# A change to a kernel

A Trainium2 kernel in raw Bass. Each change is traced through the code before it is run; then its result is given, and at the end why.

## The inputs

From the reference program:

~~~python
kernel_name = 'mk_decoder_preln_d2_seqx_r8_c05b1f'
~~~

The reference program's inputs, by name, type and shape:

~~~text
x: float32 [4, 256, 256]
ctx_512: float32 [4, 256, 64]
L0_attn_log_decay: float32 [16]
L0_attn_Wq: float32 [256, 256]
L0_attn_Wk: float32 [256, 256]
L0_attn_Wv: float32 [256, 256]
L0_attn_Wo: float32 [256, 256]
L0_attn_Wg1: float32 [256, 16]
L0_attn_Wg2: float32 [16, 256]
L0_attn_norm_w: float32 [256]
L0_xattn_W: float32 [1, 128]
L0_xattn_b: float32 [1]
L0_ffn_gate_w: float32 [16, 256]
L0_ffn_w1: float32 [16, 352, 256]
L0_ffn_w2: float32 [16, 256, 176]
L0_ffn_shared_w1: float32 [704, 256]
L0_ffn_shared_w2: float32 [256, 352]
L1_attn_wq: float32 [256, 256]
L1_attn_wk: float32 [256, 256]
L1_attn_wv: float32 [256, 256]
L1_attn_wo: float32 [256, 256]
L1_xattn_Wq: float32 [2048, 256]
L1_xattn_w_kc_q: float32 [16, 128, 192]
L1_xattn_w_kc_kv: float32 [16, 128, 64]
L1_xattn_W_qr: float32 [16, 192, 64]
L1_xattn_W_kr: float32 [16, 64, 64]
L1_xattn_Wo: float32 [256, 2048]
L1_ffn_gate_w: float32 [16, 256]
L1_ffn_w13: float32 [16, 352, 256]
L1_ffn_w2: float32 [16, 256, 176]
L1_ffn_sw13: float32 [704, 256]
L1_ffn_sw2: float32 [256, 352]
~~~

## The kernel

This version passes the check below. Parts that the changes do not touch are left out, as marked.

~~~python
from contextlib import ExitStack
import numpy as np
import concourse.bass as bass
from concourse import mybir
F32 = mybir.dt.float32
F32R = mybir.dt.float32r
BF16 = mybir.dt.bfloat16
ALU = mybir.AluOpType
ACT = mybir.ActivationFunctionType
AX = mybir.AxisListType.X
P = 128
D = 256
NB, SEQ = 4, 256
TILES = NB * SEQ // P
KD = D // P
HEADS, HD = 16, 16
EPS = 1e-5
NEG = -1e30
HALF = 512
E, TOP_K, INNER, SHARED = 16, 6, 176, 352
CHUNKS = -(-(E * INNER + SHARED) // P)
PACK = 4 * 128 + 256 + 128
RING = 5
XH, XK, XQ, XR, XC = 16, 128, 192, 64, 64
GROUPS = XH // 4
LO = XQ // 2
def pack_layout():
    at, n = {}, 0
    for name, width in (("wq", 4 * D), ("kcq", 4 * XQ), ("qrT", 2 * 4 * LO), ("krT", 4 * XC), ("kckv", 4 * XC), ("woT", 4 * D)):
        at[name] = (n, n + width)
        n += width
    return at, n
XP, XPACK = pack_layout()
def cx_layout():
    at, n = {}, 0
    for name, width in (("cosq", 3 * 2 * SEQ), ("sinq", 3 * 2 * SEQ), ("coskv", SEQ), ("sinkv", SEQ), ("gmask", 6), ("slot2", 2)):
        at[name] = (n, n + width)
        n += width
    return at, n
CX, CX_W = cx_layout()
STAGES = 6
def const_layout():
    at, n = {}, 0
    for name, width in (("ident", 128), ("dist", SEQ), ("causal", SEQ), ("neg_qs", 128),
                        ("even", 1), ("odd", 1), ("even_s", 1), ("odd_s", 1), ("block_ones", 128), ("pick16", 128), ("ones", 128),
                        ("cos", SEQ), ("sin", SEQ)):
        at[name] = (n, n + width)
        n += width
    return at, n
CONST, CONST_W = const_layout()
def build(nc, d, out, stages):
    with ExitStack() as ctx:
        def sb(name, shape, dt=F32, c=ctx):
            return c.enter_context(nc.sbuf_tensor(name, shape, dt))
        def sem(name):
            return ctx.enter_context(nc.semaphore(name))
        ps = ctx.enter_context(nc.psum_tensor("ps", [P, 8, 512], F32))
        X = sb("X", [P, TILES, D])
# ... lines 59 to 67 left out
        def k(name):
            a, b = CONST[name]
            return cst[:, a:b]
# ... lines 71 to 85 left out
        with phase:
# ... lines 87 to 94 left out
            rrec = sb("rrec", [P, 2, 512], c=phase)
            on = sb("on", [P, 4, SEQ], c=phase)
            with ExitStack() as layer0:
                DT = sb("DT", [P, HEADS, SEQ], c=layer0)
# ... lines 99 to 107 left out
        with phase:
# ... lines 109 to 118 left out
            CT = sb("CT", [64, 2, HALF], F32R, c=phase)
# ... lines 120 to 134 left out
        with phase:
            Aw = sb("Aw", [P, GROUPS, KD, 2, 4 * LO], c=phase)
            Gm = sb("Gm", [P, GROUPS, 2, 4, 128], c=phase)
            MM = sb("MM", [P, GROUPS, 2, D], c=phase)
# ... lines 139 to 153 left out
        def kx(name):
            a, b = CX[name]
            return cx[:, a:b]
# ... lines 157 to 159 left out
        x_done = sem("x_done")
# ... lines 161 to 170 left out
        pe_o, og_ready, sq_ready, pe_ss, rms_ready, rec_ready, on_ready, pe_out = map(
            sem, ("pe_o", "og_ready", "sq_ready", "pe_ss", "rms_ready", "rec_ready", "on_ready", "pe_out"))
# ... lines 173 to 192 left out
        N_FV = 24
        HALVES = 2 * NB
        SLOTS = 6
        FIRST = (4, 4)
        TURN = (4, 3)
        def score_bank(l, n):
            return FIRST[l] + n % TURN[l]
        def value_bank(l, b, m):
            return m if l else 2 * (b % 2) + m
        def out_bank(l, b):
            return 7 if l else 2 * (b % 2) + 1
        UNITS = NB * GROUPS
        def blocks(eng):
            with eng.Fori(0, CHUNKS // RING - 1) as i:
                yield i, False
            yield CHUNKS // RING - 1, True
        @block.sync
        def _(sp):
# ... lines 211 to 224 left out
            for l in range(2):
# ... lines 226 to 228 left out
                W = d[f"ffn{l}"]
                sp.wait_ge(x_done, 8 * stage)
                sp.dma_start(gwr[:, :, :], d[f"gate{l}"]).then_inc(f_gw, 16)
                for c in range(RING):
# ... lines 233 to 238 left out
                if l == 0 and stages >= 5:
                    sp.wait_ge(x_done, 8 * 3)
                    for hg in range(2):
                        sp.dma_start(wx[:, hg, :], d["wx"][hg, :, :]).then_inc(wx_in[hg], 16)
                    sp.wait_ge(x_done, 8 * 4)
                    sp.dma_start(kvc[:, :, :, :], d["kvc"]).then_inc(kvc_in, 16)
                    sp.dma_start(cx[:, :], d["cx"]).then_inc(cx_in, 16)
# ... lines 246 to 249 left out
            for b in range(NB):
                sp.wait_ge(x_done, 8 * (stages - 1) + 2 * b + 2)
                sp.dma_start(of[:, 2 * b:2 * b + 2, :], X[:, 2 * b:2 * b + 2, :]).then_inc(out_done, 16)
            sp.wait_ge(out_done, 16 * NB)
        @block.vector
        def _(v):
            def norm(n, b):
                norm_statistics(n, b)
                normalise(n, b)
            def norm_statistics(n, b):
                for t in (2 * b, 2 * b + 1):
                    if n == 0:
                        v.wait_ge(x_loaded[b], 16)
                    else:
                        v.wait_ge(x_done, 8 * (n - 1) + t + 1)
                    v.bn_stats(stats[:, t, :], X[:, t, :]).then_inc(norm_stats, 1)
                for t in (2 * b, 2 * b + 1):
                    v.wait_ge(norm_stats, 8 * n + t + 1)
                    v.bn_aggr(mv[:, t, :], stats[:, t, :]).then_inc(norm_var, 1)
            def normalise(n, b):
                two = slice(2 * b, 2 * b + 2)
                v.wait_ge(norm_sd, NB * n + b + 1)
                v.reciprocal(rstd[:, two], sd[:, two]).then_inc(norm_rstd, 1)
                v.wait_ge(norm_rstd, NB * n + b + 1)
                for t in (2 * b, 2 * b + 1):
                    v.tensor_scalar(xn[:, t, :], X[:, t, :], mv[:, t, 0:1], rstd[:, t:t + 1],
                                    ALU.subtract, ALU.mult).then_inc(norm_done, 1)
            def flat(x):
                return x.rearrange("p m s -> p (m s)")
            def project0(b):
                v.wait_ge(sig_done, 3 * b + 1)
                v.tensor_tensor(flat(qT[:, b]), ps[:, 0, :], sg[:, 0, :], ALU.mult).then_inc(q_ready, 1)
                v.wait_ge(sig_done, 3 * b + 2)
                v.scalar_tensor_tensor(flat(kE[:, b]), ps[:, 1, :], k("even"), sg[:, 1, :], ALU.mult, ALU.mult).then_inc(k_ready, 1)
                v.scalar_tensor_tensor(flat(kO[:, b]), ps[:, 1, :], k("odd"), sg[:, 1, :], ALU.mult, ALU.mult).then_inc(k_ready, 1)
                v.wait_ge(sig_done, 3 * b + 3)
                if b == 0:
                    v.wait_ge(pad_ready, 1)
                for st in range(2):
                    v.tensor_tensor(vpad[:, 2 * b + st, :, 0:HD], ps[:, 2, 256 * st:256 * st + 256].rearrange("p (h e) -> p h e", h=HEADS),
                                    sg[:, 2, 256 * st:256 * st + 256].rearrange("p (h e) -> p h e", h=HEADS), ALU.mult).then_inc(v_ready, 1)
            def project1(b):
                for j, tab in enumerate(("cos", "sin", "cos", "sin")):
                    v.wait_ge(pe_f, 4 * b + j + 1)
                    if b >= 1:
                        v.wait_ge(q_ready if j < 2 else k_sum, 4 + b if j < 2 else b)
                    v.tensor_tensor(sg[:, j, :].rearrange("p (m s) -> p m s", m=2), ps[:, j, :].rearrange("p (m s) -> p m s", m=2),
                                    k(tab).unsqueeze(1).to_broadcast([P, 2, SEQ]), ALU.mult).then_inc(rope_done, 1)
            def recip(l, b, m):
                if l == 1:
                    v.wait_ge(pe_ss, HALVES + 2 * b + m + 1)
                    v.reciprocal(rrec[:, m, :], ps[:, m, :]).then_inc(rec_ready, 1)
            def scaled(l, b, m):
                v.wait_ge(rec_ready, HALVES * l + 2 * b + m + 1)
                if b >= 1:
                    v.wait_ge(pe_out, NB * l + b)
                for e in range(2):
                    c = slice(256 * e, 256 * e + 256)
                    if l == 0:
                        v.scalar_tensor_tensor(on[:, 2 * m + e, :], og[:, m, c], normw[:, 2 * m + e:2 * m + e + 1], rrec[:, m, c],
                                               ALU.mult, ALU.mult).then_inc(on_ready, 1)
                    else:
                        v.tensor_tensor(on[:, 2 * m + e, :], og[:, m, c], rrec[:, m, c], ALU.mult).then_inc(on_ready, 1)
            def add_out(l, b):
                v.wait_ge(pe_out, NB * l + b + 1)
                for t in range(2):
                    v.tensor_tensor(X[:, 2 * b + t, :], X[:, 2 * b + t, :], ps[:, out_bank(l, b), 256 * t:256 * t + 256], ALU.add).then_inc(x_done, 1)
            def decayed(u, j):
                n = SLOTS * u + j
                v.wait_ge(pe_s, n + 1)
                bank = ps[:, score_bank(0, n), :]
                if j < 4:
                    h = 8 * (j // 2) + 2 * (2 * (u % 2) + j % 2)
                    v.tensor_tensor(P0[:, u % 2, j, :, :], bank.rearrange("p (e q) -> p e q", e=2), DT[:, h:h + 2, :], ALU.mult).then_inc(p_done, 1)
                else:
                    h = 2 * (2 * (u % 2) + j - 4)
                    v.tensor_tensor(P1[:, u % 2, j - 4::2, :, :], bank.rearrange("p (m e q) -> p m e q", m=2, e=2),
                                    DT[:, :, 0:128].rearrange("p (m h) q -> p m h q", m=2)[:, :, h:h + 2, :], ALU.mult).then_inc(p_done, 1)
            def row_max(u, j):
                n = SLOTS * u + j
                v.wait_ge(pe_s, SLOTS * HALVES + n + 1)
                bank = ps[:, score_bank(1, n), :]
                if j < 2:
                    v.tensor_reduce(nm[:, u % 2, 0, j::2, :], bank.rearrange("p (m e s) -> p m e s", m=2, e=2), AX, ALU.max, negate=True).then_inc(max_done, 1)
                else:
                    v.tensor_reduce(nm[:, u % 2, 1, j - 2, :], bank.rearrange("p (e s) -> p e s", e=2), AX, ALU.max, negate=True).then_inc(max_done, 1)
            def copy_transposed(u, g):
                n = 4 * u + g
                v.wait_ge(pe_ta, n + 1)
                v.tensor_copy(P0[:, u % 2, g, :, :].rearrange("p e q -> p (e q)"), ps[:, 2 + n % 2, :]).then_inc(ta_copied, 1)
            def attention0():
# ... lines 341 to 343 left out
                for u in range(HALVES + 2):
                    b = u // 2 - 1
                    for j in range(SLOTS):
                        if u < HALVES:
                            decayed(u, j)
                        if b < 0:
                            continue
                        if u % 2 == 0 and j in (2, 3):
                            m = j - 2
                            v.wait_ge(pe_o, 2 * b + 2)
                            v.wait_ge(gate_ready, NB)
                            v.tensor_tensor(og[:, m, :], ps[:, value_bank(0, b, m), :], sgate[:, b, m, :], ALU.mult).then_inc(og_ready, 1)
                        if (u % 2, j) == (0, 5):
                            recip(0, b, 0)
                        if (u % 2, j) == (1, 0):
                            scaled(0, b, 0)
                        if (u % 2, j) == (1, 1):
                            recip(0, b, 1)
                        if (u % 2, j) == (1, 2):
                            scaled(0, b, 1)
                        if (u % 2, j) == (1, 5):
                            add_out(0, b)
                            norm_statistics(1, b)
                        if b >= 1 and (u % 2, j) == (0, 1):
                            normalise(1, b - 1)
                normalise(1, NB - 1)
            def attention1():
                for b in range(NB):
                    project1(b)
                for u in range(HALVES + 3):
                    for j in range(SLOTS):
                        if u < HALVES:
                            row_max(u, j)
                        if j < 4 and 1 <= u <= HALVES:
                            copy_transposed(u - 1, j)
                        b = (u - 3) // 2
                        if u >= 3 and u % 2:
                            if j in (1, 3):
                                recip(1, b, j // 2)
                            if j in (2, 4):
                                scaled(1, b, j // 2 - 1)
                        if u >= 4 and (u % 2, j) == (0, 0):
                            add_out(1, b)
                            norm_statistics(4, b)
                        if u >= 4 and (u % 2, j) == (0, 3):
                            normalise(4, b)
            def experts(l):
                for kk in range(KD):
                    for hf in range(2):
                        n = 2 * kk + hf
                        v.wait_ge(f_hi, 4 * l + n + 1)
                        v.tensor_tensor(xTl[:, kk, hf, :], ps[:, n, :], xTh[:, kk, hf, :].bitcast(F32), ALU.subtract).then_inc(f_lo, 1)
                v.wait_ge(f_gwh, l + 1)
                v.tensor_tensor(gwl[:, :, :], gwr[:, :, :], gwh[:, :, :].bitcast(F32), ALU.subtract).then_inc(f_gwl, 1)
                for c in range(2):
                    split_lo(l, c, c)
                v.wait_ge(f_lg, l + 1)
                lg = ps[:, 6, 0:TILES * E].rearrange("p (t e) -> p t e", t=TILES)
# ... lines 402 to 409 left out
                v.wait_ge(f_v, base + 4)
                v.reciprocal(den[:, 1, :], den[:, 0, :]).then_inc(f_v, 1)
                v.wait_ge(f_v, base + 5)
                v.tensor_tensor(prob[:, :, 0:E], ex[:, :, :], den[:, 1, :].unsqueeze(2).to_broadcast([P, TILES, E]), ALU.mult).then_inc(f_v, 1)
# ... lines 414 to 424 left out
                if l == 1:
# ... lines 426 to 428 left out
                    v.wait_ge(f_v, base + 26)
                    v.reciprocal(den[:, 1, :], den[:, 0, :]).then_inc(f_v, 1)
                    v.wait_ge(f_v, base + 27)
                    v.tensor_tensor(comb[:, :, 0:E], comb[:, :, 0:E], den[:, 1, :].unsqueeze(2).to_broadcast([P, TILES, E]), ALU.mult).then_inc(f_v, 1)
# ... lines 433 to 449 left out
                for t in range(TILES):
                    v.wait_ge(f_yt, 4 * l + t // 2 + 1)
                    v.tensor_tensor(X[:, t, :], X[:, t, :], ps[:, 7 - t // 2, 256 * (t % 2):256 * (t % 2) + 256], ALU.add).then_inc(x_done, 1)
                    if l == 0 and t % 2:
                        norm_statistics(3, t // 2)
# ... lines 455 to 458 left out
            def split_lo(l, c, slot):
                v.wait_ge(w_hi[l], c + 1)
                v.tensor_tensor(wlo[:, slot, :], raw[:, slot, 0:PACK - 128], whi[:, slot, 0:PACK - 128].bitcast(F32), ALU.subtract).then_inc(w_lo[l], 1)
            def cross():
                v.wait_ge(x_done, 8 * 4)
                v.memset(Gm[:, :, :, :, :], 0.0).then_inc(x_zero, 1)
                v.memset(nmq[:, :, :, :], 0.0).then_inc(x_zero, 1)
# ... lines 466 to 486 left out
                def rope(w, j):
                    n = 3 * w + j
                    v.wait_ge(x_q, n + 1)
                    if w >= 1:
                        v.wait_ge(x_qr, 2 * (n - 3) + 2)
                    v.tensor_tensor(r1[:, j, :], ps[:, n % 2, :], kx("cosq")[:, 512 * j:512 * j + 512], ALU.mult).then_inc(x_r, 1)
                    v.tensor_tensor(r2[:, j, :], ps[:, n % 2, :], kx("sinq")[:, 512 * j:512 * j + 512], ALU.mult).then_inc(x_r, 1)
                def row_max(w, n):
                    v.wait_ge(x_m, 4 * w + n + 1)
                    v.tensor_reduce(nmq[:, n // 2, n % 2, 0:2], ps[:, 3 + n % 2, :].rearrange("p (e s) -> p e s", e=2),
                                    AX, ALU.max, negate=True).then_inc(x_max, 1)
                def contexts(w):
                    for ab in range(2):
                        mine, other = slice(64 * ab, 64 * ab + 64), slice(64 - 64 * ab, 128 - 64 * ab)
                        v.wait_ge(x_c, 2 * w + ab + 1)
                        v.reciprocal(recx[mine, :], ps[other, 5 + ab, :]).then_inc(x_rec, 1)
                        v.wait_ge(x_rec, 2 * w + ab + 1)
                        if w >= 1:
                            v.wait_ge(x_o, w)
                        v.tensor_tensor(ctxS[mine, :, :].rearrange("p e s -> p (e s)"), ps[mine, 5 + ab, :], recx[mine, :], ALU.mult).then_inc(x_ctx, 1)
                def add_output(b):
                    v.wait_ge(x_o, GROUPS * (b + 1))
                    for t in range(2):
                        v.tensor_tensor(X[:, 2 * b + t, :], X[:, 2 * b + t, :], ps[:, 7, 256 * t:256 * t + 256], ALU.add).then_inc(x_done, 1)
                    norm_statistics(5, b)
                for j in range(3):
# ... lines 513 to 544 left out
            if stages >= 2:
                for t in range(TILES):
# ... lines 547 to 549 left out
                    v.wait_ge(norm_done, 8 + t + 1)
                    v.scalar_tensor_tensor(X[:, t, :], xn[:, t, :], 1.0 - 0.6, X[:, t, :], ALU.mult, ALU.add).then_inc(x_done, 1)
                    if t % 2:
                        norm_statistics(2, t // 2)
# ... lines 554 to 564 left out
        def _(a):
            def norm(n, b):
                if n == 0 and b == 0:
                    a.wait_ge(eps_ready, 1)
                a.wait_ge(norm_var, 8 * n + 2 * b + 2)
                a.activation(sd[:, 2 * b:2 * b + 2], mv[:, 2 * b:2 * b + 2, 1], ACT.Sqrt, bias=epsc[:, 0:1]).then_inc(norm_sd, 1)
            def decay(heads):
                for h in heads:
                    a.activation(DT[:, h, :], k("dist"), ACT.Exp, scale=ld_bc[:, h:h + 1]).then_inc(dt_exp, 1)
            def transposed_tokens(i, b):
                a.wait_ge(pe_xt, i + 1)
                a.activation(xT4[:, :, b, :], ps[:, 7, :].rearrange("p (k s) -> p k s", k=KD), ACT.Copy).then_inc(xt_ready, 1)
            def attention0():
# ... lines 578 to 594 left out
                for b in range(NB):
# ... lines 596 to 598 left out
                    for m in range(2):
                        a.wait_ge(pe_ss, 2 * b + m + 1)
                        a.activation(rms[:, m, :], ps[:, value_bank(0, b, m), :], ACT.Ln, bias=epsc[:, 0:1], scale=1.0 / HD).then_inc(rms_ready, 1)
                    for m in range(2):
                        a.wait_ge(rms_ready, 2 * b + m + 1)
                        a.activation(rrec[:, m, :], rms[:, m, :], ACT.Exp, scale=-0.5).then_inc(rec_ready, 1)
                    norm(1, b)
            def gate(b):
                a.wait_ge(pe_gate, b + 1)
                a.activation(sgate[:, b, :, :], ps[:, 5:7, :], ACT.Sigmoid).then_inc(gate_ready, 1)
            def attention1():
                transposed_tokens(NB, 0)
                for b in range(NB):
                    if b + 1 < NB:
                        transposed_tokens(NB + b + 1, b + 1)
                    if b == 0:
                        a.wait_ge(pad_ready, 3)
                    a.wait_ge(pe_v, NB + b + 1)
                    for st in range(2):
                        a.activation(vpad[:, 2 * b + st, :, 0:HD], ps[:, 6, 256 * st:256 * st + 256].rearrange("p (h e) -> p h e", h=HEADS),
                                     ACT.Copy).then_inc(v_ready, 1)
                for u in range(HALVES + 3):
                    for j in range(SLOTS):
                        if u < HALVES:
                            probabilities(u, j)
                        if j == 0 and u >= 3 and u % 2:
                            for m in range(2):
                                a.wait_ge(pe_o, HALVES + u - 1)
                                a.activation(og[:, m, :], ps[:, value_bank(1, 0, m), :], ACT.Copy).then_inc(og_ready, 1)
                        if j in (1, 3) and 1 <= u <= HALVES:
                            n = 2 * (u - 1) + j // 2
                            a.wait_ge(pe_tb, n + 1)
                            g = 2 * (j // 2)
                            a.activation(P1[:, (u - 1) % 2, g:g + 2, :, :].rearrange("p g e q -> p (g e q)"), ps[:, 7, :], ACT.Copy).then_inc(tb_copied, 1)
                        if u >= 4 and (u % 2, j) == (0, 2):
                            norm(4, (u - 4) // 2)
            def probabilities(u, j):
                n = SLOTS * u + j
                bank = ps[:, score_bank(1, n), :]
                a.wait_ge(max_done, n + 1)
                if j < 2:
                    heads = [(Q0[:, u % 2, 2 * m + j, e, :], bank[:, 256 * m + 128 * e:256 * m + 128 * e + 128], nm[:, u % 2, 0, 2 * m + j, e:e + 1])
                             for m in range(2) for e in range(2)]
                else:
                    heads = [(Q1[:, u % 2, j - 2, e, :], bank[:, 256 * e:256 * e + 256], nm[:, u % 2, 1, j - 2, e:e + 1]) for e in range(2)]
                for dst, src, neg_max in heads:
                    last = a.activation(dst, src, ACT.Exp, bias=neg_max)
                last.then_inc(p_done, 1)
            def split_hi(l, c, slot, turn):
                a.wait_ge(raw_in[l][slot], 16 * (turn + 1))
                a.activation(whi[:, slot, :], raw[:, slot, :], ACT.Copy).then_inc(w_hi[l], 1)
            def experts(l):
                for kk in range(KD):
                    for hf in range(2):
                        n = 2 * kk + hf
                        a.wait_ge(f_pe_xt, 4 * l + n + 1)
                        a.activation(xTh[:, kk, hf, :], ps[:, n, :], ACT.Copy).then_inc(f_hi, 1)
                a.wait_ge(f_gw, 16 * (l + 1))
                a.activation(gwh[:, :, :], gwr[:, :, :], ACT.Copy).then_inc(f_gwh, 1)
                for c in range(2):
                    split_hi(l, c, c, 0)
                for hf in range(2):
                    a.wait_ge(f_lgT, 2 * l + hf + 1)
                    a.activation(lgT[:, hf, :], ps[0:E, 4 + hf, :], ACT.Copy).then_inc(f_lgTs, 1)
                a.wait_ge(f_d, l + 1)
                a.activation(ex[:, :, :], lgs[:, :, :], ACT.Exp).then_inc(f_ex, 1)
                for hf in range(2):
                    a.wait_ge(f_combT, 2 * l + hf + 1)
                    a.wait_ge(f_ones, 2 * (l + 1))
                    a.activation(CT[0:17, hf, :], ps[0:17, 6 + hf, :], ACT.Copy).then_inc(f_cth, 1)
                for i, last in blocks(a):
                    for u in range(2 * RING):
                        n = i * (2 * RING) + u
                        c = i * RING + u // 2
                        a.wait_ge(s_g[l], n + 1)
                        a.activation(sl[:, u % 2, :], ps[:, 4, :], ACT.Silu).then_inc(s_silu[l], 1)
                        a.wait_ge(s_t3[l], n + 1)
                        a.activation(ahi[:, u % 2, :], h2[:, u % 2, :], ACT.Copy).then_inc(s_ahi[l], 1)
                        if u % 2 == 0 and not (last and u // 2 + 2 >= RING):
                            split_hi(l, c + 2, (u // 2 + 2) % RING, i + (u // 2 + 2) // RING)
                for mt in range(2):
                    for hf in range(2):
                        a.wait_ge(s_y[l], 2 * CHUNKS + 1)
                        a.activation(yS[:, mt, hf, :], ps[:, 2 * mt + hf, :], ACT.Copy).then_inc(f_ys, 1)
                if l == 0:
                    for b in range(NB):
                        norm(3, b)
            def cross():
                a.wait_ge(x_done, 8 * 4)
                for hg in range(GROUPS):
                    for jj in range(4):
# ... lines 690 to 728 left out
        def _(g):
# ... lines 730 to 733 left out
            def zero_fill(l):
                g.wait_ge(x_done, 8 * (2 + 3 * l))
                g.memset(CT[:, :, :].bitcast(F32), 0.0).then_inc(f_ones, 1)
                g.memset(zeros[:, :].bitcast(F32), 0.0).then_inc(f_ones, 1)
            if stages >= 3:
                zero_fill(0)
            if stages >= 4:
                g.wait_ge(x_done, 8 * 3)
                g.memset(vpad[:, :, :, :], 0.0).then_inc(pad_ready, 1)
                g.wait_ge(pad_ready, 2)
# ... lines 744 to 766 left out
        def _(pe):
            def mm(o, l, r, start, stop):
                return pe.matmul(o, l, r, start=start, stop=stop, skip_group_check=True)
            def transposed_tokens(l, b):
                i = NB * l + b
                pe.wait_ge(norm_done, 8 * 3 * l + 2 * b + 2)
                if b >= 1:
                    pe.wait_ge(xt_ready, i)
                for kk in range(KD):
                    for t in range(2):
                        last = pe.transpose(ps[:, 7, 256 * kk + 128 * t:256 * kk + 128 * t + 128], xn[:, 2 * b + t, 128 * kk:128 * kk + 128], ident)
                last.then_inc(pe_xt, 1)
            def features(l, bank, j, b):
                w = (wqkv0, wqkv1)[l]
                for m in range(2):
                    for kk in range(KD):
                        last = mm(ps[:, bank, 256 * m:256 * m + 256], w[:, j, kk, 128 * m:128 * m + 128], xT4[:, kk, b, :], kk == 0, kk == KD - 1)
                return last
            def tokens(l, bank, j, b):
                w = (wqkv0, wqkv1)[l]
                for st in range(2):
                    for kk in range(KD):
                        last = mm(ps[:, bank, 256 * st:256 * st + 256], xT4[:, kk, b, 128 * st:128 * st + 128], w[:, j, kk, :], kk == 0, kk == KD - 1)
                return last
            def gate(b):
                pe.wait_ge(g1_ready, b + 1)
                if b >= 1:
                    pe.wait_ge(gate_ready, b)
                for grp in range(4):
                    last = mm(ps[:, 5 + grp // 2, 256 * (grp % 2):256 * (grp % 2) + 256], wg2[:, grp, :], g1S[:, b, :], True, True)
                last.then_inc(pe_gate, 1)
            def mixed_values(l, u):
                b = u // 2
                for st in range(2):
                    for m in range(2):
                        for e in range(2):
                            for gi in range(2):
                                g = 2 * (u % 2) + gi
                                last = mm(ps[32 * g:32 * g + 32, value_bank(l, b, m), 256 * e + 128 * st:256 * e + 256], vpad[:, 2 * b + st, 8 * m + 2 * g + e, :],
                                          (P0 if st == 0 else P1)[:, u % 2, 2 * m + gi, e, :], st == 0 and e == 0, st == 1)
                last.then_inc(pe_o, 1)
            def output(l, b):
                pe.wait_ge(on_ready, 4 * (NB * l + b) + 4)
                for t in range(2):
                    for grp in range(4):
                        last = mm(ps[:, out_bank(l, b), 256 * t:256 * t + 256], on[:, grp, 128 * t:128 * t + 128], wo_gap[:, l, grp, :], grp == 0, grp == 3)
                last.then_inc(pe_out, 1)
# ... lines 814 to 828 left out
            def scores_by_query(u, j):
                n, b = SLOTS * u + j, u // 2
                if n >= TURN[1]:
                    pe.wait_ge(p_done, SLOTS * HALVES + n - TURN[1] + 1)
                bank = ps[:, score_bank(1, n), :]
                if j < 2:
                    mm(bank.rearrange("p (e s) -> p e s", e=4), identb[:, :], negqs[:, :].unsqueeze(1).to_broadcast([P, 4, 128]), True, False)
                else:
                    mm(bank.rearrange("p (e s) -> p e s", e=2)[:, :, 128:256], identb[:, :], negqs[:, :].unsqueeze(1).to_broadcast([P, 2, 128]), True, False)
                g = 2 * (u % 2) + j % 2
                r = slice(32 * g, 32 * g + 32)
                for m in ((0, 1) if j < 2 else (j // 2 - 1,)):
                    for e, kk in enumerate((kE, kO)):
                        if j < 2:
                            c = 256 * m + 128 * e
                            last = mm(bank[:, c:c + 128], qT[r, b, m, 0:128], kk[r, b, m, 0:128], False, True)
                        else:
                            last = mm(bank[:, 256 * e:256 * e + 256], qT[r, b, m, 128:256], kk[r, b, m, :], False, True)
                last.then_inc(pe_s, 1)
            def transpose_a(u, g):
                n, par = 4 * u + g, u % 2
                pe.wait_ge(p_done, SLOTS * (HALVES + u) + 3 + g)
                if n >= 2:
                    pe.wait_ge(ta_copied, n - 1)
                for e in range(2):
                    pe.transpose(ps[:, 2 + n % 2, 256 * e:256 * e + 128], Q0[:, par, g, e, :], ident)
                    last = pe.transpose(ps[:, 2 + n % 2, 256 * e + 128:256 * e + 256], Q1[:, par, g, e, 0:128], ident)
                last.then_inc(pe_ta, 1)
            def transpose_b(u, half):
                n, par = 2 * u + half, u % 2
                if n >= 1:
                    pe.wait_ge(tb_copied, n)
                if half == 0 and u >= 3 and u % 2:
                    pe.wait_ge(x_done, 8 * 3 + 2 * ((u - 3) // 2) + 2)
                for c in range(4):
                    last = pe.transpose(ps[:, 7, 128 * c:128 * c + 128], Q1[:, par, 2 * half + c // 2, c % 2, 128:256], ident)
                last.then_inc(pe_tb, 1)
            def attention0():
                pe.wait_ge(const_loaded, 16)
                transposed_tokens(0, 0)
                pe.wait_ge(w0_loaded, 16 * 5)
                for b in range(NB):
                    if b + 1 < NB:
                        transposed_tokens(0, b + 1)
                    pe.wait_ge(xt_ready, b + 1)
                    if b >= 1:
# ... lines 875 to 886 left out
                gate(NB - 1)
                for u in range(HALVES + 2):
                    for j in range(SLOTS):
                        if u < HALVES:
                            if j == 0 and u % 2 == 0:
                                pe.wait_ge(q_ready, u // 2 + 1)
# ... lines 893 to 895 left out
                            scores_by_key(u, j)
                        if j == 1 and 1 <= u <= HALVES:
                            w = u - 1
                            pe.wait_ge(v_ready, 2 * (w // 2) + 2)
                            if w == 0:
                                pe.wait_ge(k_ready, 2 * NB)
                            if w == 4:
                                pe.wait_ge(x_done, 2)
                            if w == 6:
                                pe.wait_ge(x_done, 4)
                            pe.wait_ge(p_done, SLOTS * w + 6)
                            mixed_values(0, w)
                        b = u // 2 - 1
                        if b >= 0 and (u % 2, j) == (0, 4):
                            for m in range(2):
                                pe.wait_ge(sq_ready, 2 * b + m + 1)
                                mm(ps[:, value_bank(0, b, m), :], k("block_ones"), sq[:, m, :], True, True).then_inc(pe_ss, 1)
                        if b >= 0 and (u % 2, j) == (1, 4):
                            output(0, b)
            def attention1():
                pe.wait_ge(w1_loaded, 16)
                transposed_tokens(1, 0)
                for b in range(NB):
                    if b + 1 < NB:
                        transposed_tokens(1, b + 1)
                    pe.wait_ge(xt_ready, NB + b + 1)
                    if b == 0:
                        pe.wait_ge(x_done, 8 * 2 + 4)
                    else:
                        pe.wait_ge(v_ready, 2 * (NB + b))
                    tokens(1, 6, 4, b).then_inc(pe_v, 1)
                    for j in range(4):
                        if b >= 1:
                            pe.wait_ge(rope_done, 4 * (b - 1) + j + 1)
                        features(1, j, j, b).then_inc(pe_f, 1)
                pe.wait_ge(setup_v, 2)
                for u in range(HALVES + 3):
                    for j in range(SLOTS):
                        if u < HALVES:
                            if j == 0 and u % 2 == 0:
                                pe.wait_ge(q_ready, NB + u // 2 + 1)
                                pe.wait_ge(k_ready, 2 * (NB + u // 2) + 2)
                            if u == 0 and j == 2:
                                pe.wait_ge(v_ready, 4 * NB)
                            if u == 0 and j == 0:
                                pe.wait_ge(x_done, 8 * 3)
                            scores_by_query(u, j)
                        if j < 4 and 1 <= u <= HALVES:
                            if u == 1 and j == 0:
                                pe.wait_ge(rope_done, 4 * NB)
                            transpose_a(u - 1, j)
                            if j % 2:
                                transpose_b(u - 1, j // 2)
                        b = (u - 3) // 2
                        if u >= 3 and u % 2 and j == 1:
                            for m in range(2):
                                pe.wait_ge(og_ready, HALVES + 2 * b + m + 1)
                                mm(ps[:, value_bank(1, b, m), :], k("pick16"), og[:, m, :], True, True).then_inc(pe_ss, 1)
                        if u >= 3 and u % 2 and j == 5:
                            pe.wait_ge(tb_copied, min(2 * u, 2 * HALVES))
                            output(1, b)
                        if j == 5 and 1 <= u <= HALVES:
                            w = u - 1
                            pe.wait_ge(ta_copied, 4 * w + 4)
                            pe.wait_ge(tb_copied, 2 * w + 2)
                            if w >= 2 and w % 2 == 0:
                                pe.wait_ge(rec_ready, HALVES + w)
                            mixed_values(1, w)
            def experts(l):
                stage = 2 + 3 * l
                for kk in range(KD):
                    for hf in range(2):
                        for t in range(4):
                            pe.wait_ge(norm_done, 8 * stage + 4 * hf + t + 1)
                            last = pe.transpose(ps[:, 2 * kk + hf, 128 * t:128 * t + 128], xn[:, 4 * hf + t, 128 * kk:128 * kk + 128], ident)
                        last.then_inc(f_pe_xt, 1)
                pe.wait_ge(f_lo, 4 * (l + 1))
                pe.wait_ge(f_gwl, l + 1)
                for hf in range(2):
# ... lines 975 to 987 left out
                def gate_up(n, u):
                    slot, hf = u // 2 % RING, u % 2
                    pe.wait_ge(w_lo[l], nchunk(n, u) + 1)
                    pe.wait_ge(s_silu[l], n)
                    three(4, whi, wlo, slot, 0, hf).then_inc(s_g[l], 1)
                    pe.wait_ge(s_t2[l], n)
                    three(5, whi, wlo, slot, 256, hf).then_inc(s_u[l], 1)
                def three(bank, hi, lo, slot, col, hf):
                    first = True
                    for w, x in ((hi, xTh), (lo, xTh), (hi, xTl)):
                        for kk in range(KD):
                            last = mm(ps[:, bank, :], w[:, slot, col + 128 * kk:col + 128 * kk + 128], x[:, kk, hf, :], first, False)
                            first = False
                    return last
                def weights_of_experts(n, u):
                    pe.wait_ge(s_t3[l], n)
                    mm(ps[:, 6, :], whi[0:64, u // 2 % RING, PACK - 128:PACK], CT[:, u % 2, :], True, True).then_inc(s_c[l], 1)
                def down(n, u):
                    slot, hf = u // 2 % RING, u % 2
                    pe.wait_ge(s_alo[l], n + 1)
                    for mt in range(2):
                        for w, x in ((whi, ahi), (wlo, ahi), (whi, alo)):
                            last = mm(ps[:, 2 * mt + hf, :], w[:, slot, 512 + 128 * mt:640 + 128 * mt], x[:, u % 2, :], False, False)
                    last.then_inc(s_y[l], 1)
                def nchunk(n, u):
                    return cur[0] * RING + u // 2
                cur = [0]
                gate_up(0, 0)
                for t in range(TILES):
                    if t == 0:
                        pe.wait_ge(f_v, 24 if l == 0 else 24 + 28)
                    last = pe.transpose(ps[0:17, 6 + t // 4, 128 * (t % 4):128 * (t % 4) + 128], comb[:, t, :], ident)
                    if t % 4 == 3:
# ... lines 1021 to 1030 left out
                        down(n, u)
                pe.wait_ge(f_ys, 4 * (l + 1))
                for t in range(TILES):
                    for mt in range(2):
                        last = pe.transpose(ps[:, 7 - t // 2, 256 * (t % 2) + 128 * mt:256 * (t % 2) + 128 * mt + 128],
                                            yS[:, mt, t // 4, 128 * (t % 4):128 * (t % 4) + 128], ident)
                    if t % 2:
                        last.then_inc(f_yt, 1)
            def cross():
                def part_of(slot, name, rows=P):
                    a, b = XP[name]
                    return wx[0:rows, slot, a:b]
                pe.wait_ge(rec_ready, 2 * HALVES)
                for hg in range(GROUPS):
                    slot = hg % 2
                    pe.wait_ge(wx_in[slot], 16 * (hg // 2 + 1))
                    wq = part_of(slot, "wq").rearrange("p (h d) -> p h d", h=4)
                    kcq = part_of(slot, "kcq").rearrange("p (h q) -> p h q", h=4)
                    qrT = part_of(slot, "qrT", XR).rearrange("p (h f) -> p h f", h=2)
                    krT = part_of(slot, "krT", XR)
                    kckv = part_of(slot, "kckv").rearrange("p (h c) -> p h c", h=4)
                    woT = part_of(slot, "woT").rearrange("p (h n) -> p h n", h=4)
                    for jj in range(4):
                        if hg >= 1:
                            pe.wait_ge(x_a, 4 * (hg - 1) + jj + 1)
# ... lines 1056 to 1069 left out
                    b = hg
                    pe.wait_ge(*((xt_ready, 8 + b) if b else (x_done, 8 * 4)))
                    pe.wait_ge(norm_done, 8 * 4 + 2 * b + 2)
                    for kk in range(KD):
# ... lines 1074 to 1084 left out
                def latent_queries(w, j):
                    b, hg, n = w // GROUPS, w % GROUPS, 3 * w + j
                    if n >= 2:
                        pe.wait_ge(x_r, 2 * (n - 2) + 2)
                    for part in range(2):
                        for kk in range(KD):
                            last = mm(ps[:, n % 2, 256 * part:256 * part + 256], Aw[:, hg, kk, part, 128 * j:128 * j + 128], xT4[:, kk, b, :], kk == 0, kk == 1)
                    last.then_inc(x_q, 1)
                def query_side(w):
                    pe.wait_ge(x_qr, 6 * w + 6)
                    if w >= 1:
                        pe.wait_ge(x_bd, w)
                    for pair in range(2):
                        n = 0
                        for piece in (2 * pair, 2 * pair + 1):
                            j = pair + piece % 2
                            for part in range(2):
                                last = mm(ps[:, 2, 256 * pair:256 * pair + 256], Gm[:, w % GROUPS, part, piece, :], qr[:, j, part, :], n == 0, n == 3)
                                n += 1
                    last.then_inc(x_t, 1)
                def max_scores(w, n):
                    st, ab = n // 2, n % 2
                    r = slice(64 * ab, 64 * ab + 64)
                    if n == 0:
                        pe.wait_ge(x_ts, w + 1)
                    if n >= 2:
                        pe.wait_ge(x_max, 4 * w + n - 1)
                    elif w >= 1:
                        pe.wait_ge(x_p, 4 * w + n - 1)
                    for pair in range(2):
                        last = mm(ps[:, 3 + ab, 256 * pair:256 * pair + 256], tS[r, pair, 128 * st:128 * st + 128], kvT[r, w // GROUPS, :], True, True)
                    last.then_inc(x_m, 1)
                def transposed_maxima(w):
                    pe.wait_ge(x_max, 4 * w + 4)
                    for st in range(2):
                        last = pe.transpose(ps[:, 2, 128 * st:128 * st + 128], nmq[:, st, :, :].rearrange("p a n -> p (a n)"), ident)
                    last.then_inc(x_nmt, 1)
                def scores(w):
                    pe.wait_ge(x_bd, w + 1)
                    for n in range(4):
                        lt, ab = n // 2, n % 2
                        r = slice(64 * ab, 64 * ab + 64)
                        if n >= 2:
                            pe.wait_ge(x_p, 4 * w + n - 1)
                        mm(ps[:, 3 + ab, :], kvT[r, w // GROUPS, 128 * lt:128 * lt + 128], tS[r, :, :].rearrange("p e s -> p (e s)"), True, False)
                        mm(ps[:, 3 + ab, :], onesx[r, :], BDx[r, :, :].rearrange("p e s -> p (e s)"), False, True).then_inc(x_s, 1)
                def weighted_contexts(w):
                    for ab in range(2):
                        for lt in range(2):
                            pe.wait_ge(x_p, 4 * w + 2 * lt + ab + 1)
                            last = mm(ps[:, 5 + ab, :], kvaug[:, 2 * (w // GROUPS) + lt, ab, :], Px[:, lt, ab, :], lt == 0, lt == 1)
                        last.then_inc(x_c, 1)
                def output(w):
                    b, hg = w // GROUPS, w % GROUPS
                    pe.wait_ge(x_ctx, 2 * w + 2)
                    if w == 0:
                        pe.wait_ge(x_kvt, 2)
                    elif hg == 0:
                        pe.wait_ge(x_done, 8 * 4 + 2 * b)
                    for t in range(2):
                        for pair in range(2):
                            last = mm(ps[:, 7, 256 * t:256 * t + 256], ctxS[:, pair, 128 * t:128 * t + 128], MM[:, hg, pair, :],
                                      hg + t + pair == 0, hg == 3 and pair == 1)
                    last.then_inc(x_o, 1)
# ... lines 1149 to 1170 left out
            if stages >= 2:
                pe.wait_ge(xb_loaded, 16 * 3)
                for t in range(TILES):
# ... lines 1174 to 1176 left out
                    else:
                        pe.wait_ge(x_done, 8)
                    mm(ps[:, t % 4, 0:SEQ], xb_l[:, b, 128 * (t % 2):128 * (t % 2) + 128], xb_r[:, b, :], True, True).then_inc(pe_xb, 1)
            if stages >= 3:
# ... lines 1181 to 1190 left out
    def put(name, a):
        lo, hi = CONST[name]
        c[:, lo:hi] = np.asarray(a, np.float32).reshape(P, hi - lo)
# ... lines 1194 to 1217 left out
    def put(name, a):
        lo, hi = CX[name]
        c[:, lo:hi] = np.asarray(a, np.float32).reshape(P, hi - lo)
    def angles(dim, feature):
        inv = np.float32(1.0) / np.float32(10000.0) ** (np.arange(0, dim, 2, dtype=np.float32) / np.float32(dim))
        return (pos * inv[feature // 2][..., None]).astype(np.float32)
# ... lines 1224 to 1236 left out
    def put(name, a):
        lo, hi = XP[name]
        o[:, 0:a.shape[1], lo:hi] = a.reshape(GROUPS, a.shape[1], hi - lo)
    def by_group(a, *axes):
        return a.reshape((GROUPS, 4) + a.shape[1:]).transpose(axes)
# ... lines 1242 to 1248 left out
def rows_to_lhs(w):
    return w.reshape(KD, P, -1).transpose(1, 0, 2)
def gap_rows(w):
    n = w.shape[1]
    o = np.zeros((4, 32, 4, n), w.dtype)
    w = w.reshape(2, 4, 2, HD, n)
    for m in range(2):
        for e in range(2):
            o[:, 0:HD, 2 * m + e] = w[m, :, e]
    return o.reshape(P, 4, n)
# ... lines 1259 to 1261 left out
    def rows(experts, shared):
        o = np.zeros((total, D), np.float32)
        o[:flat] = experts.reshape(flat, D)
        o[flat:flat + SHARED] = shared
        return o
# ... lines 1267 to 1282 left out
    half = (64, NB, SEQ)
# ... lines 1284 to 1307 left out
def kernel(**inputs):
# ... lines 1309 to 1314 left out
    for name, a in lay_out(inputs).items():
        a = _np.ascontiguousarray(a)
        arrays[f"in_{name}"] = a
        aps[name] = nc.dram_tensor(f"in_{name}", a.shape, _mybir.dt.from_np(a.dtype), kind="ExternalInput").ap()
    out = nc.dram_tensor("out", (NB, SEQ, D), F32, kind="ExternalOutput").ap()
# ... lines 1320 to 1323 left out
~~~

## The check

Each version is built for the chip and then run in the instruction-level simulator with its race detector on. The run must end, and the outputs must be finite and agree with the reference within bounds. A version can fail by a data race, a semaphore race, a deadlock, NaN or inf, wrong values, a read of memory that it has not written, or a refusal by the build. The simulator fills memory that was never written with NaN and refuses most reads of bytes that still belong to an earlier tile.

## Change 1, to the kernel above

~~~diff
--- before.py
+++ after.py
@@ -295,12 +295,12 @@
                         v.wait_ge(q_ready if j < 2 else k_sum, 4 + b if j < 2 else b)
                     v.tensor_tensor(sg[:, j, :].rearrange("p (m s) -> p m s", m=2), ps[:, j, :].rearrange("p (m s) -> p m s", m=2),
                                     k(tab).unsqueeze(1).to_broadcast([P, 2, SEQ]), ALU.mult).then_inc(rope_done, 1)
-            def recip(l, b, m):
-                if l == 1:
-                    v.wait_ge(pe_ss, HALVES + 2 * b + m + 1)
-                    v.reciprocal(rrec[:, m, :], ps[:, m, :]).then_inc(rec_ready, 1)
+            def recip(b, m, e):
+                c = slice(256 * e, 256 * e + 256)
+                v.wait_ge(pe_ss, HALVES + 2 * b + m + 1)
+                v.reciprocal(rrec[:, m, c], ps[:, m, c]).then_inc(rec_ready, 1)
             def scaled(l, b, m):
-                v.wait_ge(rec_ready, HALVES * l + 2 * b + m + 1)
+                v.wait_ge(rec_ready, 2 * b + m + 1 if l == 0 else 2 * NB + 4 * b + 2 * m + 2)
                 if b >= 1:
                     v.wait_ge(pe_out, NB * l + b)
                 for e in range(2):
@@ -353,12 +353,8 @@
                             v.wait_ge(pe_o, 2 * b + 2)
                             v.wait_ge(gate_ready, NB)
                             v.tensor_tensor(og[:, m, :], ps[:, value_bank(0, b, m), :], sgate[:, b, m, :], ALU.mult).then_inc(og_ready, 1)
-                        if (u % 2, j) == (0, 5):
-                            recip(0, b, 0)
                         if (u % 2, j) == (1, 0):
                             scaled(0, b, 0)
-                        if (u % 2, j) == (1, 1):
-                            recip(0, b, 1)
                         if (u % 2, j) == (1, 2):
                             scaled(0, b, 1)
                         if (u % 2, j) == (1, 5):
@@ -370,23 +366,22 @@
             def attention1():
                 for b in range(NB):
                     project1(b)
-                for u in range(HALVES + 3):
+                for u in range(HALVES + 4):
                     for j in range(SLOTS):
                         if u < HALVES:
                             row_max(u, j)
                         if j < 4 and 1 <= u <= HALVES:
                             copy_transposed(u - 1, j)
                         b = (u - 3) // 2
-                        if u >= 3 and u % 2:
-                            if j in (1, 3):
-                                recip(1, b, j // 2)
-                            if j in (2, 4):
+                        if 3 <= u <= HALVES + 1 and u % 2 and 1 <= j <= 4:
+                            recip(b, (j - 1) // 2, (j - 1) % 2)
+                            if j % 2 == 0:
                                 scaled(1, b, j // 2 - 1)
-                        if u >= 4 and (u % 2, j) == (0, 0):
-                            add_out(1, b)
-                            norm_statistics(4, b)
-                        if u >= 4 and (u % 2, j) == (0, 3):
-                            normalise(4, b)
+                        if u >= 4 and (u % 2, j) == (0, 5):
+                            add_out(1, (u - 4) // 2)
+                            norm_statistics(4, (u - 4) // 2)
+                        if u >= 5 and (u % 2, j) == (1, 5):
+                            normalise(4, (u - 5) // 2)
             def experts(l):
                 for kk in range(KD):
                     for hf in range(2):
@@ -617,7 +612,7 @@
                     for st in range(2):
                         a.activation(vpad[:, 2 * b + st, :, 0:HD], ps[:, 6, 256 * st:256 * st + 256].rearrange("p (h e) -> p h e", h=HEADS),
                                      ACT.Copy).then_inc(v_ready, 1)
-                for u in range(HALVES + 3):
+                for u in range(HALVES + 4):
                     for j in range(SLOTS):
                         if u < HALVES:
                             probabilities(u, j)
@@ -630,8 +625,8 @@
                             a.wait_ge(pe_tb, n + 1)
                             g = 2 * (j // 2)
                             a.activation(P1[:, (u - 1) % 2, g:g + 2, :, :].rearrange("p g e q -> p (g e q)"), ps[:, 7, :], ACT.Copy).then_inc(tb_copied, 1)
-                        if u >= 4 and (u % 2, j) == (0, 2):
-                            norm(4, (u - 4) // 2)
+                        if u >= 5 and (u % 2, j) == (1, 1):
+                            norm(4, (u - 5) // 2)
             def probabilities(u, j):
                 n = SLOTS * u + j
                 bank = ps[:, score_bank(1, n), :]
@@ -858,8 +853,8 @@
                 n, par = 2 * u + half, u % 2
                 if n >= 1:
                     pe.wait_ge(tb_copied, n)
-                if half == 0 and u >= 3 and u % 2:
-                    pe.wait_ge(x_done, 8 * 3 + 2 * ((u - 3) // 2) + 2)
+                if half == 0 and u >= 4 and u % 2 == 0:
+                    pe.wait_ge(x_done, 8 * 3 + 2 * ((u - 4) // 2) + 2)
                 for c in range(4):
                     last = pe.transpose(ps[:, 7, 128 * c:128 * c + 128], Q1[:, par, 2 * half + c // 2, c % 2, 128:256], ident)
                 last.then_inc(pe_tb, 1)
@@ -947,19 +942,19 @@
                             if j % 2:
                                 transpose_b(u - 1, j // 2)
                         b = (u - 3) // 2
-                        if u >= 3 and u % 2 and j == 1:
+                        if 3 <= u <= HALVES + 1 and u % 2 and j == 1:
                             for m in range(2):
                                 pe.wait_ge(og_ready, HALVES + 2 * b + m + 1)
                                 mm(ps[:, value_bank(1, b, m), :], k("pick16"), og[:, m, :], True, True).then_inc(pe_ss, 1)
-                        if u >= 3 and u % 2 and j == 5:
+                        if u >= 4 and (u % 2, j) == (0, 4):
                             pe.wait_ge(tb_copied, min(2 * u, 2 * HALVES))
-                            output(1, b)
+                            output(1, (u - 4) // 2)
                         if j == 5 and 1 <= u <= HALVES:
                             w = u - 1
                             pe.wait_ge(ta_copied, 4 * w + 4)
                             pe.wait_ge(tb_copied, 2 * w + 2)
                             if w >= 2 and w % 2 == 0:
-                                pe.wait_ge(rec_ready, HALVES + w)
+                                pe.wait_ge(rec_ready, 2 * NB + 2 * w)
                             mixed_values(1, w)
             def experts(l):
                 stage = 2 + 3 * l
@@ -1040,7 +1035,7 @@
                 def part_of(slot, name, rows=P):
                     a, b = XP[name]
                     return wx[0:rows, slot, a:b]
-                pe.wait_ge(rec_ready, 2 * HALVES)
+                pe.wait_ge(rec_ready, 6 * NB)
                 for hg in range(GROUPS):
                     slot = hg % 2
                     pe.wait_ge(wx_in[slot], 16 * (hg // 2 + 1))
~~~

### Trace

1. The hunks, in order.
- H1: `recip(b, m, e)` handles one 256-column half of `rrec[:, m]` and `ps[:, m]`, with two `rec_ready` increments per m. The `rec_ready` wait in `scaled` is changed.
- H2: the `recip(0, ...)` calls leave the VectorE `attention0`.
- H3: the VectorE `attention1` loop runs to `HALVES + 4`. `recip` sits at odd u, j 1..4, `add_out` at (even u, j 5), `normalise(4, ...)` at (odd u, j 5).
- H4: the ScalarE loop runs to `HALVES + 4`. `norm(4, ...)` moves to (odd u ≥ 5, j 1).
- H5: the `x_done` wait in `transpose_b` (bank 7) moves to even arguments ≥ 4.
- H6: on TensorE the `pick16` guard gains an upper bound, `output(1, ...)` moves to (even u ≥ 4, j 4), and the `rec_ready` wait becomes `2 * NB + 2 * w`. The TensorE loop stays `HALVES + 3`.
- H7: TensorE `cross` waits for `rec_ready` at `6 * NB`.

2. H1, H2, H7: counts of `rec_ready`. Layer 0 gives 8 increments from the ScalarE Exp. The old `recip` with l = 0 emitted nothing, so H2 removes no instruction and no wait. Layer 1 now gives 4 per b. `scaled(1, b, m)` waits for 8 + 4b + 2m + 2: b=0, m=0 gives 10, after two recips; b=3, m=1 gives 24, the total, and `6 * NB` = 24. `mixed_values(1, w)` waits for 8 + 2w: w=2 gives 12, all four recips of b=0; w=6 gives 20, those of b=2. The counts agree, and banks 0 and 1 are not overwritten before the recips have read them.

3. H3 ranges. `recip` runs at u = 3, 5, 7, 9 with b = 0..3. `add_out` runs at u = 4, 6, 8, 10, and `normalise` at u = 5, 7, 9, 11. The range of 12 covers u = 11. Every b occurs once.

4. H4: the ScalarE loop was lengthened, and one block in it has no upper bound:
`if j == 0 and u >= 3 and u % 2:` followed by `a.wait_ge(pe_o, HALVES + u - 1)` and the copy into `og`.
With the old range of 11, u stopped at 10, so the block ran at u = 3, 5, 7, 9 and waited for `pe_o` 10, 12, 14, 16. With the range of 12 it also runs at u = 11 and waits for 8 + 11 − 1 = 18. The matching TensorE guard received `3 <= u <= HALVES + 1` in H6, as did the VectorE one in H3; this one is not in the diff.

5. Can `pe_o` reach 18? The printed increment is `last.then_inc(pe_o, 1)` in `mixed_values`. It is called in `attention0` at `j == 1 and 1 <= u <= HALVES`, 8 times, and in `attention1` at `j == 5 and 1 <= u <= HALVES`, 8 times. The total is 16, which matches the last old wait of 16. The cross stage signals its own semaphores (`x_c`, `x_o`, `x_s`). Parts of `cross`, `experts` and `scores_by_key` are left out; no printed line adds to `pe_o` beyond 16. ScalarE therefore stops at u = 11, j = 0.

6. What follows that stop. `norm(4, (u - 5) // 2)` for b = 3 sits at u = 11, j = 1, behind the stuck wait, so `norm_sd` never reaches 4·4 + 3 + 1 = 20. VectorE `normalise(4, 3)` waits for that value and blocks. TensorE `cross` waits for `norm_done` at 32 + 2b + 2, and the store waits on `x_done` for the last stage. The run cannot end. Whether something fails earlier has to be traced, above all in bank 7.

7. H5, H6: bank 7 is written by `transpose_b` and by `output(1, b)` (`out_bank` = 7), and read by the ScalarE copy into `P1` and by `add_out`. Write U for the loop index; `transpose_b` receives U − 1.
- U=4: `transpose_b(3, 0)` at j 1 (n=6), `transpose_b(3, 1)` at j 3 (n=7), `output(1, 0)` at j 4 waits `tb_copied` ≥ min(8, 16) = 8, all copies n = 0..7. The write follows the last read.
- U=5, j 1: `transpose_b(4, 0)` waits `x_done` ≥ 24 + 0 + 2 = 26, the two adds of `add_out(1, 0)`. The read is complete before the overwrite.
- U=6: `output(1, 1)` waits 12; U=7: `transpose_b(6, 0)` waits 28.
- U=8: `output(1, 2)` waits 16. No `transpose_b` runs at U=9.
- U=10: `output(1, 3)` writes bank 7 again. Is `add_out(1, 2)` finished? The old code had the same gap between U=7 and U=9, closed there by `transpose_b(7, 0)` at U=8 waiting for 30. Now no direct wait exists. `output` waits `on_ready` ≥ 4·7 + 4 = 32, given by `scaled(1, 3, 1)` at VectorE u=9, j 4, which comes after `add_out(1, 2)` at u=8, j 5. Between them `norm_statistics(4, 2)` runs `v.wait_ge(x_done, 8 * (n - 1) + t + 1)` with t = 4, 5, that is 29 and 30. VectorE has thus waited for both adds to complete before `scaled`, and the chain orders the write.

8. A cycle earlier in the loop? TensorE U=4, j 4 needs `on_ready` from VectorE u=3, j 4, which needs `pe_ss` from U=3, j 1. VectorE u=4, j 5 waits `pe_out` 5 from U=4, j 4; before it, `row_max(4, 5)` waits for scores (4, 5), which TensorE issues after `output`, and scores (4, 5) needs `p_done` of slot (4, 2), whose `row_max` is earlier on VectorE. TensorE U=5: scores (5, 0) and (5, 1) need slots (4, 3) and (4, 4), then `transpose_b(4, 0)` waits for `add_out` at u=4, j 5, which needs nothing from U=5. ScalarE u=5, j 1 first waits `pe_tb` 9 from that transpose, then `norm(4, 0)` waits `norm_var` 34 from u=4, j 5. VectorE `normalise(4, 0)` at u=5, j 5 follows. No cycle forms for b = 0, and b = 1, 2 repeat it shifted by two.

9. The buffers `on`, `og`, `rrec`. `scaled(1, b, m)` waits `pe_out` ≥ 4 + b: for b=1 at u=5 that is 5, given at U=4, j 4, so `on` is free. `recip` at j 3 and 4 touches bank 1 while TensorE writes banks 2 to 7 until `mixed_values` at j 5, which waits as in step 2. `rrec[:, m]` for b=1 is rewritten at u=5, after the `x_done` waits of `norm_statistics` at u=4, which follow `scaled` of b=0 in the queue. The ScalarE copy into `og` at u=5 waits `pe_o` 12, from `mixed_values(1, 3)` at U=4, j 5, issued after `output(1, 0)` has waited for `on_ready` 20; the reads of `og` by `scaled` are complete. The halved `reciprocal` reads fp32 PSUM on VectorE and writes SBUF, a legal pair of operands.

10. Weighing. The reordered bank 7 accesses close by waits in steps 7 to 9, the riskiest being `output(1, 3)`, closed through `on_ready` and the `x_done` waits of `norm_statistics`. The extra ScalarE trip at u = 11 waits for `pe_o` ≥ 18 while only 16 increments are printed, on every schedule. The version is expected to hang there, with VectorE, TensorE and the output store stuck behind it.

Verdict before the run: it deadlocks (chance of passing: 3 in 100).

### Result

The version deadlocked.

~~~text
DeadlockException: Deadlock detected!
simulate(): machine quiescent with 56 timeline(s) still parked — deadlock:
  core 0 I-1276: parked on SemWait { wait: SyncWait { sync_type: semaphore, id: 111, ant_name: Some("norm_sd"), wait_mode: sem_ge_imm, wait_value: Some(20), wait_reg: None }, receive_overhead_ns: 7 }
  core 0 I-138: parked on SemWait { wait: SyncWait { sync_type: semaphore, id: 167, ant_name: Some("x_mm"), wait_mode: sem_ge_imm, wait_value: Some(1), wait_reg: None }, receive_overhead_ns: 0 }
  core 0 I-2806: parked on SemWait { wait: SyncWait { sync_type: semaphore, id: 141, ant_name: Some("pe_o"), wait_mode: sem_ge_imm, wait_value: Some(18), wait_reg: None }, receive_overhead_ns: 8 }
[cut]
~~~

## Trying a fix

Steps 4 to 6 found this fault. The message's `pe_o` wait for 18 is the ScalarE `og` copy at u = 11, and the `norm_sd` wait for 20 is VectorE's `normalise(4, 3)` behind it. The copy block needs the upper bound that its TensorE and VectorE counterparts received.

~~~diff
--- before.py
+++ after.py
@@ -617,5 +617,5 @@
                         if u < HALVES:
                             probabilities(u, j)
-                        if j == 0 and u >= 3 and u % 2:
+                        if j == 0 and 3 <= u <= HALVES + 1 and u % 2:
                             for m in range(2):
                                 a.wait_ge(pe_o, HALVES + u - 1)
~~~

With the bound the block runs at u = 3, 5, 7, 9 and waits for `pe_o` 10 to 16, which the sixteen increments supply. At u = 11 ScalarE goes straight to `norm(4, 3)`, whose `norm_var` comes from VectorE at u = 10, so `norm_sd` reaches 20. The risk is a race that the hang hid, in bank 7 or in the cross stage, where left-out lines may rest on the old order; the printed waits appear to order these accesses. Chance of passing: 85 in 100.

The patched version passed the check.

The run confirms that with the bound the program ends and passes the race checks, so the feared second fault in bank 7 or the cross stage did not show. The patched version was not run on a chip. The patch cures the fault and gives up no overlap and no part of the change. Another place would be the loop's range, kept at `HALVES + 3` with `norm(4, NB - 1)` called after it.

## Why change 1 failed

The deciding rule comes from the code: a wait above the total of a semaphore's increments is never met. Before the change the range `HALVES + 3` protected the unbounded block, because it ended the odd trips at u = 9. A chip would hang too (not run): the count holds on every schedule, and the Trainium skill, Debugging Trainium Hangs, names unsatisfiable semaphore waits as a cause of hangs.

The trace in hindsight. Steps 4 and 5 decided it. The hang and its message bear out that no left-out line lifts `pe_o` to the value waited for, the doubt that step 5 had marked. The bank 7 ordering of steps 7 to 9 stands unchanged in the patched version, which passed the simulator.

To carry over. When a change lengthens an unrolled engine loop, run every guarded block in that loop for the new last trips, including blocks the diff does not touch, and compare each wait value with the total increments of its semaphore.
